# A change to a kernel

A Trainium2 kernel in Tile. Each change is traced through the code before it is run; then its result is given, and at the end why.

## The kernel

This version passes the check below. Parts that the changes do not touch are left out, as marked.

~~~python
import math
from contextlib import ExitStack
import concourse.bass as bass
import concourse.tile as tile
from concourse import mybir
from concourse._compat import with_exitstack
from concourse.masks import make_identity
F32 = mybir.dt.float32
BF16 = mybir.dt.bfloat16
I32 = mybir.dt.int32
AF = mybir.ActivationFunctionType
ALU = mybir.AluOpType
AX = mybir.AxisListType
PSUM = bass.MemoryType.PSUM
DRAM = bass.MemoryType.DRAM
P = 128
GN = 4
GE = 4
AHEAD = 3
TI = 18
TO = 17
UE = 9
EPS = 1e-5
SLOPE = 0.2
TOP_K = 2
CAPACITY_FACTOR = 1.25
@with_exitstack
def gnn_ffn_kernel(ctx: ExitStack, tc: tile.TileContext, x, src, dst, W, att_src, att_dst, bias,
                   g_gamma, g_beta, Wr, br, W1, b1, W2, b2, f_gamma, f_beta, out):
    nc = tc.nc
    N, D = x.shape
    E = src.shape[0]
    H, C = att_src.shape
    HC = H * C
    NX, _, F = W1.shape
    KD = D // P
    KF = F // P
    KH = HC // P
    C1 = C + 1
    MW = H * C1
    TW = MW + H
    NT = -(-N // P)
    NA = (NT + 1) * P
    groups = [list(range(t, min(t + GN, NT))) for t in range(0, NT, GN)]
    def rows(t):
        return min(P, N - t * P)
    ctx.enter_context(tc.manual_schedule())
    keep = ctx.enter_context(tc.tile_pool(name="keep", bufs=1))
    dram = ctx.enter_context(tc.tile_pool(name="dram", bufs=1, space=DRAM))
    table = dram.tile([N, TW], F32, name="table")
    target = dram.tile([N, 2 * H], F32, name="target")
    x1 = dram.tile([N, D], F32, name="x1")
    x1b = dram.tile([N, D], F32, name="x1b")
    acc = [dram.tile([NA, MW], F32, name=f"acc{i}") for i in range(2)]
    both = [dram.tile([D, N], F32, name=f"both{i}") for i in range(2)]
    def node_rows(t2d, ts, w):
        full = [t for t in ts if rows(t) == P]
        got = []
        if full:
            a = t2d[full[0] * P:(full[-1] + 1) * P, 0:w]
            got.append((P, 0, len(full), a.rearrange("(c p) d -> p c d", p=P)))
        if len(full) < len(ts):
            t = ts[-1]
            a = t2d[t * P:t * P + rows(t), 0:w]
            got.append((rows(t), len(full), len(ts), a.rearrange("(c p) d -> p c d", c=1)))
        return got
    def spans(ts):
        full = [t for t in ts if rows(t) == P]
        got = [(P, 0, len(full))] if full else []
        if len(full) < len(ts):
            got.append((rows(ts[-1]), len(full), len(ts)))
        return got
    def across(v, n):
        return bass.AP(tensor=v.tensor, offset=v.offset, ap=[[0, P], [1, n]])
    first = ExitStack()
    once = first.enter_context(tc.tile_pool(name="once", bufs=1))
    early = ExitStack()
    pa1 = early.enter_context(tc.tile_pool(name="pa1", bufs=1))
    W_sb = pa1.tile([P, KD, HC], F32, name="W_sb")
    nc.scalar.dma_start(W_sb, W.rearrange("(k p) f -> p k f", p=P))
    att_c = pa1.tile([P, 2, KH], F32, name="att_c")
    for s, att in enumerate((att_src, att_dst)):
        with nc.allow_non_contiguous_dma(reason="one value of each row"):
            nc.scalar.dma_start(att_c[:, s, :], bass.AP(tensor=att.tensor, offset=att.offset,
                                                        ap=[[1, P], [P, KH]]))
    def load_rows(pool, name, of, ts, bufs):
        got = pool.tile([P, GN, D], F32, name=name, bufs=bufs)
        for r, c0, c1, a in node_rows(of, ts, D):
            nc.sync.dma_start(got[:r, c0:c1, :], a)
        return got
    pa = early.enter_context(tc.tile_pool(name="pa", bufs=3))
    xg = {i: load_rows(pa, "xa", x, ts, 5) for i, ts in enumerate(groups[:4])}
    CE = -(-E // P)
    CE += -CE % 16
    NC_ = -(-E // CE)
    last_n = E - (NC_ - 1) * CE
    FAR = 2 * N + 2 * P
    drow_i = pa1.tile([P, CE], I32, name="drow_i")
    nc.gpsimd.memset(drow_i, FAR)
    srow_i = pa1.tile([P, CE], I32, name="srow_i")
# ... lines 101 to 110 left out
    ends_i = pa1.tile([P, 4], I32, name="ends_i")
# ... lines 112 to 121 left out
    for name, v in (("bias", bias), ("gg", g_gamma), ("gb", g_beta), ("fg", f_gamma), ("fb", f_beta)):
        vec[name] = keep.tile([P, D], F32, name=f"v_{name}")
        nc.sync.dma_start(vec[name], across(v, D))
    Wr_sb = keep.tile([P, KD, NX], F32, name="Wr_sb")
    nc.sync.dma_start(Wr_sb, Wr.rearrange("(k p) e -> p k e", p=P))
    br_sb = keep.tile([1, NX], F32, name="br_sb")
    nc.sync.dma_start(br_sb, br.rearrange("(o e) -> o e", o=1))
    b1_sb = keep.tile([NX, F], F32, name="b1_sb")
    nc.sync.dma_start(b1_sb, b1)
    b2_sb = keep.tile([NX, D], F32, name="b2_sb")
    nc.sync.dma_start(b2_sb, b2)
    ident = keep.tile([P, P], F32, name="ident")
    make_identity(nc, ident)
    i_pj = once.tile([P, P], I32, name="i_pj")
    nc.gpsimd.iota(i_pj, pattern=[[1, P]], base=0, channel_multiplier=-1)
    i_p = keep.tile([P, 1], I32, name="i_p")
    nc.gpsimd.iota(i_p, pattern=[[1, 1]], base=0, channel_multiplier=1)
    pcol = keep.tile([P, 1], F32, name="pcol")
    nc.vector.tensor_copy(pcol, i_p)
    eps = keep.tile([P, 1], F32, name="eps")
    nc.vector.memset(eps, EPS)
    ones_c = keep.tile([P, 1], F32, name="ones_c")
    nc.vector.memset(ones_c, 1.0)
    ones_r = keep.tile([1, P], F32, name="ones_r")
    nc.vector.memset(ones_r, 1.0)
    guess = keep.tile([1, TOP_K, NX], F32, name="guess")
    nc.vector.memset(guess, 0.0)
    earlier = keep.tile([1, NX, NX], F32, name="earlier")
    number = keep.tile([1, NX], F32, name="number")
    w1s = keep.tile([P, TOP_K, KD, F], F32, name="w1s")
    w2s = keep.tile([P, TOP_K, KF, D], F32, name="w2s")
    b1c = keep.tile([P, KF, TOP_K], F32, name="b1c")
    b2c = keep.tile([P, KD, TOP_K], F32, name="b2c")
    chosen = keep.tile([1, TOP_K + 1, NX], F32, name="chosen")
    def moments(pool, mv, ts, get):
        bn = pool.tile([P, GN, 6], F32, name="bn")
        for j, t in enumerate(ts):
            r = rows(t)
            nc.vector.bn_stats(bn[:r, j, :], get(j, r))
            nc.vector.bn_aggr(mv[:r, j, :], bn[:r, j, :])
    def inverse_std(pool, rstd, mv, ts):
        std = pool.tile([P, GN], F32, name="std")
        for r, c0, c1 in spans(ts):
            nc.scalar.activation(std[:r, c0:c1], mv[:r, c0:c1, 1], AF.Sqrt, bias=eps[:r])
            nc.vector.reciprocal(rstd[:r, c0:c1], std[:r, c0:c1])
    def norm_stats(pool, mv, rstd, ts, get):
        moments(pool, mv, ts, get)
        inverse_std(pool, rstd, mv, ts)
    ad_all = pa1.tile([P, NT, 2 * H], F32, name="ad_all")
    nc.gpsimd.memset(ad_all[:, NT - 1, :], 0.0)
    tg_all = once.tile([P, NT, 2 * H], F32, name="tg_all")
    t3_all = once.tile([P, NT, 6 * H + 1], BF16, name="t3_all")
    prow = once.tile([P, 1], F32, name="prow")
    nc.vector.tensor_scalar(prow, pcol, 1.0, None, op0=ALU.add)
    nc.gpsimd.tensor_copy(t3_all[:, :, 6 * H], prow.to_broadcast([P, NT]))
    psa = early.enter_context(tc.tile_pool(name="psa", bufs=2, space=PSUM))
    attbd = pa1.tile([P, KH, 2 * H], F32, name="attbd")
# ... lines 179 to 182 left out
    part = pa1.tile([P, P], F32, name="part")
    nc.vector.memset(part, 1.0 / D)
    p_m = psa.tile([P, 2, D], F32, name="pT")
# ... lines 186 to 189 left out
    WT = pa1.tile([P, KH, D], F32, name="WT")
    for k in range(KH):
        pw = psa.tile([P, 2, D], F32, name="pT")
# ... lines 193 to 195 left out
    WE = pa1.tile([P, KD, HC + 2 * H], F32, name="WE")
    nc.vector.tensor_copy(WE[:, :, :HC], W_sb)
    for d in range(KD):
        pw = psa.tile([P, 2, D], F32, name="pT")
# ... lines 200 to 202 left out
        nc.vector.tensor_copy(WE[:, d, HC:], pw[:, 0, :2 * H])
    pairs = [list(range(t, min(t + 2, NT))) for t in range(0, NT, 2)]
    PG = GN // 2
    tbs, xTs, stats = {}, {}, {}
    def row_stats(q):
        if q >= len(pairs):
            return
        g, ts = q // PG, groups[q // PG]
        if q % PG == 0:
            if g not in xg:
                xg[g] = load_rows(pa, "xa", x, ts, 5)
            stats[g] = (pa.tile([P, GN, 2], F32, name="mv", bufs=4),
                        pa.tile([P, GN], F32, name="rstd", bufs=4))
        mv = stats[g][0]
        bn = pa.tile([P, 2, 6], F32, name="bn")
        for i, t in enumerate(pairs[q]):
            r, j = rows(t), t % GN
            nc.vector.bn_stats(bn[:r, i, :], xg[g][:r, j, :])
            nc.vector.bn_aggr(mv[:r, j, :], bn[:r, i, :])
    def deviations(q):
        if 0 <= q < len(pairs) and pairs[q][-1] == groups[q // PG][-1]:
            mv, rstd = stats[q // PG]
            inverse_std(pa, rstd, mv, groups[q // PG])
    def transposed(q):
        if q >= len(pairs):
            return
        g = q // PG
        pT = psa.tile([P, 2, D], F32, name="pT")
        for i, t in enumerate(pairs[q]):
            r, j = rows(t), t % GN
            for d in range(KD):
                nc.tensor.transpose(pT[:, i, d * P:d * P + r], xg[g][:r, j, d * P:(d + 1) * P],
                                    ident[:r, :r])
        xTs[q] = pa.tile([P, 2, KD, P], F32, name="xT")
        pv = pT.rearrange("p i (d q) -> p i d q", d=KD)
        for r, c0, c1 in spans(pairs[q]):
            nc.scalar.copy(xTs[q][:, c0:c1, :, :r], pv[:, c0:c1, :, :r])
        if pairs[q][-1] == groups[g][-1]:
            del xg[g]
            if g + 5 < len(groups):
                xg[g + 5] = load_rows(pa, "xa", x, groups[g + 5], 5)
    def products(q):
        g, ts = q // PG, groups[q // PG]
        if q % PG == 0:
            tbs[g] = pa.tile([P, GN, TW], F32, name="tb")
        tb = tbs[g]
        ph = psa.tile([P, 2, 512], F32, name="ph")
        xT = xTs.pop(q)
        for i, t in enumerate(pairs[q]):
            r = rows(t)
            for d in range(KD):
                nc.tensor.matmul(ph[:r, i, :HC + 2 * H], xT[:, i, d, :r], WE[:, d, :],
                                 start=(d == 0), stop=(d == KD - 1))
        t0 = pairs[q][0]
        j0 = t0 % GN
        rstd = stats[g][1]
        for i, t in enumerate(pairs[q]):
            r, j = rows(t), t % GN
            nc.scalar.mul(tb[:r, j, :MW].rearrange("p (h c) -> p h c", h=H)[:, :, :C],
                          ph[:r, i, :HC].rearrange("p (h c) -> p h c", h=H), rstd[:r, j:j + 1])
            nc.scalar.mul(ad_all[:r, t, :], ph[:r, i, HC:HC + 2 * H], rstd[:r, j:j + 1])
        if pairs[q][-1] == ts[-1]:
            for r, c0, c1 in spans(ts):
                nc.gpsimd.memset(
                    tb[:r, c0:c1, :MW].rearrange("p t (h c) -> p t h c", h=H)[:, :, :, C], 1.0)
                nc.gpsimd.tensor_copy(tb[:r, c0:c1, MW:],
                                      ad_all[:r, ts[0] + c0:ts[0] + c1, :H])
            for r, c0, c1, a in node_rows(table, ts, TW):
                nc.sync.dma_start(a, tb[:r, c0:c1, :])
            del tbs[g], stats[g]
    def target_values(t0, t1):
        n = t1 - t0
        tg = tg_all[:, t0:t1, :]
        z = pa.tile([P, n, H], F32, name="z", bufs=1)
# ... lines 277 to 280 left out
        for i in range(3):
            part = t3_all[:, t0:t1, 2 * H * i:2 * H * (i + 1)]
            nc.vector.tensor_copy(part, left)
            if i < 2:
                rest = pa.tile([P, n, 2 * H], F32, name=f"rest{i}", bufs=1)
                nc.vector.tensor_sub(rest, left, part)
                left = rest
    def tables(others):
        steps = len(pairs)
        transposed(0)
        for q in range(4):
            row_stats(q)
            deviations(q - 1)
        done = 0
        for q in range(steps):
            deviations(q + 3)
            transposed(q + 1)
            products(q)
            row_stats(q + 4)
            next(others, None)
            at = pairs[q][0]
            if at - done >= NT // 3 and steps - q > 4:
                target_values(done, at)
                done = at
        for _ in others:
            pass
        target_values(done, NT)
    stat = keep.tile([P, NT, 3], F32, name="stat")
    mean = keep.tile([1, D], F32, name="mean")
    sm0 = keep.tile([1, D + 1], F32, name="sm0")
    def node_tiles(pool, ts, *sources):
        a = [pool.tile([P, GN, MW], F32, name=f"a{i}") for i in range(len(sources))]
        for a_s, a_d in zip(a, sources):
            for r, c0, c1, a_r in node_rows(a_d, ts, MW):
                nc.sync.dma_start(a_s[:r, c0:c1, :], a_r)
        xc = pool.tile([P, GN, D + 1], F32, name="xc")
        for r, c0, c1, a_r in node_rows(x, ts, D):
            nc.sync.dma_start(xc[:r, c0:c1, :D], a_r)
        return *a, xc
    def nodes(pool, pm, a0, xc, ts, parts=((0, NT),), pool1=None):
        t0 = ts[0]
        den = pool.tile([P, GN, H], F32, name="den")
# ... lines 323 to 327 left out
        o = (pool1 or pool).tile([P, GN, D], F32, name="o")
        ob = (pool1 or pool).tile([P, GN, D], F32, name="ob")
# ... lines 330 to 338 left out
        mv = pool.tile([P, GN, 2], F32, name="mvc")
        moments(pool, mv, ts, lambda j, r: ob[:r, j, :])
        yield
        rstd = pool.tile([P, GN], F32, name="rstdc")
        off = pool.tile([P, GN], F32, name="offc")
        inverse_std(pool, rstd, mv, ts)
        for r, c0, c1 in spans(ts):
            nc.vector.scalar_tensor_tensor(off[:r, c0:c1], mv[:r, c0:c1, 0], -1.0,
                                           rstd[:r, c0:c1], op0=ALU.mult, op1=ALU.mult)
        for j, t in enumerate(ts):
            r = rows(t)
            nc.scalar.activation(o[:r, j, :], ob[:r, j, :], AF.Identity, bias=off[:r, j:j + 1],
                                 scale=rstd[:r, j:j + 1])
        yield
        for r, c0, c1 in spans(ts):
# ... lines 354 to 359 left out
        mv2 = pool.tile([P, GN, 2], F32, name="mv2")
# ... lines 361 to 366 left out
        rstd2 = pool.tile([P, GN], F32, name="rstd2")
        inverse_std(pool, rstd2, mv2, ts)
        for r, c0, c1 in spans(ts):
# ... lines 370 to 372 left out
            nc.vector.scalar_tensor_tensor(stat[:r, t0 + c0:t0 + c1, 2], mv2[:r, c0:c1, 0], -1.0,
                                           rstd2[:r, c0:c1], op0=ALU.mult, op1=ALU.mult)
        for j, t in enumerate(ts):
            r = rows(t)
            nc.tensor.matmul(pm[-1], stat[:r, t, 1:2], xc[:r, j, :],
# ... lines 378 to 381 left out
        if t0 < parts[-1][0]:
            yield
            with_beta((pool1 or pool).tile([P, GN, D], F32, name="xb"), xc, ts)
    def with_beta(xb, xc, ts):
        for r, c0, c1 in spans(ts):
            nc.vector.tensor_add(xb[:r, c0:c1, :], xc[:r, c0:c1, :D],
                                 vec["fb"][:r, None, :].to_broadcast([r, c1 - c0, D]))
        for r, c0, c1, a in node_rows(x1b, ts, D):
            nc.sync.dma_start(a, xb[:r, c0:c1, :])
    def row_mean(to, sm, n):
        nc.vector.tensor_scalar(to, sm[:, :D], sm[:, D:], 1.0 / n, op0=ALU.subtract, op1=ALU.mult)
    def logits(p, pool, m, name):
# ... lines 394 to 397 left out
        mean_c = pool.tile([P, KD], F32, name=f"mean_c{name}")
# ... lines 399 to 405 left out
        lg = pool.tile([1, NX], F32, name=f"lg{name}")
        nc.vector.tensor_add(lg, p_lg, br_sb)
        return lg
    def best(pool, v, oh, name):
        vj = v[:, None, :].to_broadcast([1, NX, NX])
        ve = v[:, :, None].to_broadcast([1, NX, NX])
        gt, same, tied, ahead = (pool.tile([1, NX, NX], F32, name=f"{n}{name}")
# ... lines 413 to 418 left out
        rank = pool.tile([1, NX], F32, name=f"rank{name}")
# ... lines 420 to 422 left out
    CT = TI * P
    tiles_of = [TO] * (NT - 1) + [TI]
    src_c = once.tile([P, TI, NT], I32, name="src_c")
    wrow_d = dram.tile([NT, CT], BF16, name="wrow_d")
    jrow = once.tile([P, P], F32, name="jrow")
    in_order = once.tile([1, 1], I32, name="in_order")
    BITS = (N - 1).bit_length()
    assert BITS + 7 <= 24
    pq = early.enter_context(tc.tile_pool(name="pq", bufs=1))
    psq = early.enter_context(tc.tile_pool(name="psq", bufs=1, space=PSUM))
    def stretches():
        i_ej = pq.tile([1, NX, NX], I32, name="i_ej")
        nc.gpsimd.iota(i_ej, pattern=[[-1, NX], [1, NX]], base=0, channel_multiplier=0)
        i_e = pq.tile([1, NX], I32, name="i_e")
        nc.gpsimd.iota(i_e, pattern=[[1, NX]], base=0, channel_multiplier=0)
        p_few = psq.tile([P, 8], F32, name="p_few")
# ... lines 439 to 441 left out
        yield
        first_of = pq.tile([P, NT], I32, name="first_of")
        nc.gpsimd.iota(first_of, pattern=[[P, NT]], base=0, channel_multiplier=0)
        first_f = pq.tile([P, NT], F32, name="first_f")
        nc.vector.tensor_copy(first_f, first_of)
        tcol = pq.tile([P, 1], F32, name="tcol")
        nc.vector.tensor_scalar(tcol, pcol, float(P), None, op0=ALU.mult)
        yield
        ends = pq.tile([P, 4], F32, name="ends")
        nc.vector.tensor_copy(ends, ends_i)
        under = pq.tile([P, NT], F32, name="under")
        nc.vector.tensor_scalar(under, first_f, ends[:, 0:1], None, op0=ALU.is_lt)
        bound = pq.tile([P, 1], F32, name="bound")
        nc.vector.tensor_reduce(bound, under, AX.X, ALU.add)
        nc.vector.tensor_scalar(bound, bound, float(P), None, op0=ALU.mult)
        yield
        less = pq.tile([P, CE], F32, name="less")
        nc.vector.tensor_scalar(less, drow_i, bound, None, op0=ALU.is_lt)
        yield
        n_less = pq.tile([P, 1], F32, name="n_less")
        nc.vector.tensor_reduce(n_less, less, AX.X, ALU.add)
        yield
        here = pq.tile([P, NT], F32, name="here")
        nc.vector.tensor_scalar(here, first_f, bound, n_less, op0=ALU.is_equal, op1=ALU.mult)
        past = pq.tile([P, NT], F32, name="past")
        nc.vector.tensor_scalar(past, first_f, ends[:, 3:4], None, op0=ALU.is_gt)
        nc.vector.scalar_tensor_tensor(here, past, float(CE), here, op0=ALU.mult, op1=ALU.max)
        yield
# ... lines 470 to 473 left out
        start_i = pq.tile([P, 1], I32, name="start_i")
        nc.vector.tensor_scalar(start_i[:NT], p_first[:NT], float(E - CT), None, op0=ALU.min)
        drow2 = pq.tile([P, CT], I32, name="drow2")
        srow2 = pq.tile([P, CT], I32, name="srow2")
# ... lines 478 to 482 left out
        column = pq.tile([P, CT], I32, name="column")
        nc.gpsimd.iota(column, pattern=[[1, CT]], base=0, channel_multiplier=0)
        by_tile = pq.tile([P, 6], F32, name="by_tile")
        first_c, edges_c, nodes_c, rest_c, half_c, mid_c = (by_tile[:NT, i:i + 1] for i in range(6))
        after = pq.tile([P, 1], F32, name="after")
# ... lines 488 to 493 left out
        nc.vector.tensor_scalar(nodes_c, tcol[:NT], -1.0, float(N), op0=ALU.mult, op1=ALU.add)
        nc.vector.tensor_scalar(nodes_c, nodes_c, float(P), None, op0=ALU.min)
        nc.vector.tensor_sub(rest_c, edges_c, nodes_c)
        nc.vector.tensor_scalar(half_c, rest_c, -0.5, 0.5, op0=ALU.mult, op1=ALU.add)
# ... lines 498 to 500 left out
        bad = pq.tile([P, 4], F32, name="bad")
        reach = pq.tile([P, 1], F32, name="reach")
# ... lines 503 to 510 left out
        loop = pq.tile([P, CE], F32, name="loop")
# ... lines 512 to 521 left out
        place = pq.tile([P, CT], F32, name="place")
# ... lines 523 to 525 left out
        above = pq.tile([P, CT], I32, name="above")
        nc.vector.tensor_scalar(above[:NT], place[:NT], float(P - 1), float(1 << BITS),
                                op0=ALU.min, op1=ALU.mult)
        yield
        packed = pq.tile([P, CT], I32, name="packed")
        nc.vector.tensor_tensor(packed[:NT], above[:NT], srow2[:NT], ALU.add)
        yield
        for b in range(7):
# ... lines 534 to 536 left out
            nc.vector.copy_predicated(packed[:NT, :CT - step], above[:NT, step:],
                                      packed[:NT, step:])
            yield
        srow = pq.tile([P, CT], F32, name="srow")
        nc.gpsimd.tensor_copy(srow[:NT], packed[:NT])
        nc.scalar.activation(place[:NT], column[:NT], AF.Square, bias=mid_c)
        none = pq.tile([P, CT], I32, name="none")
# ... lines 544 to 548 left out
        wrow_b = pq.tile([P, CT], BF16, name="wrow_b")
# ... lines 550 to 552 left out
        for k0 in range(0, TI, 4):
            n = min(4, TI - k0)
            p_t = psq.tile([P, 4, P], F32, name="p_t")
            for k in range(n):
# ... lines 557 to 562 left out
        badt = pq.tile([P, 2], F32, name="badt")
        room = pq.tile([P, 1], F32, name="room")
# ... lines 565 to 574 left out
        counts = pq.tile([1, 6], F32, name="counts")
        nc.vector.tensor_copy(counts, p_bad)
        nc.vector.tensor_scalar(counts[:, 3:4], counts[:, 3:4], float(N), None, op0=ALU.not_equal)
        n_bad = pq.tile([1, 1], F32, name="n_bad")
# ... lines 579 to 582 left out
    ewc = keep.tile([P, 3 * TOP_K], F32, name="ewc")
    hit = keep.tile([1, 1], I32, name="hit")
    def route(pool, p0):
        def row(name, *shape):
            return pool.tile([1, *shape], F32, name=f"r_{name}", bufs=1)
        lg = yield from logits(p0, pool, mean, "")
        def softmax(v, name):
            mx, sh, ex, sm, rc, res = (row(f"{name}{i}", n)
                                       for i, n in enumerate((1, NX, NX, 1, 1, NX)))
            nc.vector.tensor_reduce(mx, v, AX.X, ALU.max)
            nc.vector.tensor_scalar(sh, v, mx, None, op0=ALU.subtract)
            yield
            nc.scalar.activation(ex, sh, AF.Exp)
            yield
            nc.vector.tensor_reduce(sm, ex, AX.X, ALU.add)
            nc.vector.reciprocal(rc, sm)
            nc.vector.tensor_scalar(res, ex, rc, None, op0=ALU.mult)
            return res
# ... lines 601 to 606 left out
        sc = row("sc", NX)
        nc.vector.tensor_scalar(sc, il, capacity, 1.0, op0=ALU.mult, op1=ALU.min)
        rs = row("rs", NX)
        nc.vector.tensor_mul(rs, rw, sc)
# ... lines 611 to 647 left out
    def by_tiles():
        AH = 2
        V = 6 * H + 1
        units = [(t, k0, min(UE, tiles_of[t] - k0)) for t in range(NT)
                 for k0 in range(0, tiles_of[t], UE)]
        with tc.tile_pool(name="pe", bufs=1) as pe, \
                tc.tile_pool(name="pcw", bufs=2) as pcw, tc.tile_pool(name="pco", bufs=1) as pco, \
                tc.tile_pool(name="psh", bufs=3, space=PSUM) as psh, \
                ExitStack() as st:
            of_edges = ExitStack()
            psc = of_edges.enter_context(tc.tile_pool(name="psc", bufs=1, space=PSUM))
            pw = of_edges.enter_context(tc.tile_pool(name="pw", bufs=2))
            pwg = of_edges.enter_context(tc.tile_pool(name="pwg", bufs=AH + 2))
            psa2 = of_edges.enter_context(tc.tile_pool(name="psa2", bufs=2, space=PSUM))
            psw = of_edges.enter_context(tc.tile_pool(name="psw", bufs=2, space=PSUM))
            pm = [psc.tile([1, D + 1], F32, name="pm")]
            LATE = groups[-2][0]
            parts = ((0, GN), (GN, LATE), (LATE, NT))
            got, wb, ohT, oh, ad, ms, po, group = {}, {}, {}, {}, {}, {}, {}, {}
            def gather(u):
                t, k0, n = u
                got[u] = pwg.tile([P, UE, TW], F32, name="rows_w")
                for k in range(n):
                    nc.gpsimd.indirect_dma_start(
                        out=got[u][:, k, :], out_offset=None, in_=table,
                        in_offset=bass.IndirectOffsetOnAxis(ap=src_c[:, k0 + k, t:t + 1], axis=0))
            def is_last(u):
                return u[1] + u[2] == tiles_of[u[0]]
            def tile_rows(t):
                if t < NT:
                    wb[t] = pw.tile([P, CT], BF16, name="wb")
                    c = tiles_of[t] * P
                    nc.sync.dma_start(wb[t][:, :c], wrow_d[t:t + 1, :c].to_broadcast([P, c]))
            def across_rows(u):
                t, k0, n = u
                ohT[u] = pw.tile([P, UE * P], BF16, name="ohT", bufs=3)
                nc.vector.tensor_scalar(ohT[u][:, :n * P], wb[t][:, k0 * P:(k0 + n) * P], pcol,
                                        None, op0=ALU.is_equal)
                if is_last(u):
                    del wb[t]
                    tile_rows(t + 2)
            def targets(u):
                t, k0, n = u
                ad[u] = psa2.tile([P, UE * (V + H)], F32, name="ad")
                for k in range(n):
                    nc.tensor.matmul(ad[u][:, k * V:(k + 1) * V], ohT[u][:, k * P:(k + 1) * P],
                                     t3_all[:, t, :], start=True, stop=True)
                del ohT[u]
            def values(u):
                return ad[u][:, :u[2] * V].rearrange("p (k v) -> p k v", v=V)
            def edge_weights(u):
                return ad[u][:, UE * V:UE * V + u[2] * H].rearrange("p (k h) -> p k h", h=H)
            def weights(u):
                n = u[2]
                rs, av = got[u][:, :n], values(u)
                adv = pw.tile([P, UE, 2 * H], F32, name="adv")[:, :n]
                nc.vector.tensor_reduce(
                    adv, av[:, :, :6 * H].rearrange("p k (s v) -> p k v s", s=3), AX.X, ALU.add)
                z, z2, z3 = (pw.tile([P, UE, H], F32, name=name)[:, :n]
                             for name in ("zw", "z2w", "z3w"))
                nc.vector.tensor_add(z, rs[:, :, MW:], adv[:, :, :H])
                nc.vector.scalar_tensor_tensor(z2, z, SLOPE, z, op0=ALU.mult, op1=ALU.max)
                nc.vector.tensor_sub(z3, z2, adv[:, :, H:])
                nc.scalar.activation(edge_weights(u), z3, AF.Exp)
            def edge_rows(u):
                n = u[2]
                oh[u] = pw.tile([P, UE, P], F32, name="oh")
                nc.vector.tensor_tensor(oh[u][:, :n], jrow[:, None, :].to_broadcast([P, n, P]),
                                        values(u)[:, :, 6 * H:].to_broadcast([P, n, P]),
                                        ALU.is_equal)
            def messages(u):
                n = u[2]
                ms[u] = pw.tile([P, UE, MW], F32, name="ms")
                nc.vector.tensor_tensor(
                    ms[u][:, :n].rearrange("p t (h c) -> p t h c", h=H),
                    got.pop(u)[:, :n, :MW].rearrange("p t (h c) -> p t h c", h=H),
                    edge_weights(u)[:, :, :, None].to_broadcast([P, n, H, C1]), ALU.mult)
                del ad[u]
            def sums(u):
                t, k0, n = u
                if k0 == 0:
                    po[t] = psw.tile([P, MW], F32, name="po_w")
                m, e = ms.pop(u), oh.pop(u)
                for k in range(n):
                    nc.tensor.matmul(po[t], e[:, k, :], m[:, k, :], start=(k0 + k == 0),
                                     stop=(k0 + k == tiles_of[t] - 1))
            def node_sums(t):
                j, r = t % GN, rows(t)
                a0 = group[t // GN][0]
                nc.vector.scalar_tensor_tensor(a0[:r, j, :], a0[:r, j, :], 2.0, po.pop(t)[:r],
                                               op0=ALU.mult, op1=ALU.add)
            def likely():
                nc.vector.tensor_copy(sm0, pm[-1])
                mean0 = pe.tile([1, D], F32, name="mean0")
                row_mean(mean0, sm0, GN * P)
                p = psh.tile([P, GN * P], F32, name="ph_e")
# ... lines 744 to 747 left out
                prod = pe.tile([1, TOP_K, NX], F32, name="prod_l")
                for k in range(TOP_K):
                    nc.vector.tensor_mul(prod[:, k, :], guess[:, k, :], number)
                which = pe.tile([1, TOP_K], F32, name="which")
                nc.vector.tensor_reduce(which, prod, AX.X, ALU.add)
                which_i = pe.tile([1, TOP_K], I32, name="which_i")
# ... lines 754 to 765 left out
            def experts(g):
                ts = groups[g]
                xe = load_rows(pe, "xe", x1, ts, 1)
                yield
                for j, t in enumerate(ts):
                    r = rows(t)
                    nc.scalar.activation(xe[:r, j, :], xe[:r, j, :], AF.Identity,
# ... lines 773 to 776 left out
                for d in range(KD):
                    pT.append(psh.tile([P, GN * P], F32, name="ph_e"))
                    for j, t in enumerate(ts):
                        r = rows(t)
                        nc.tensor.transpose(pT[d][:, j * P:j * P + r],
                                            xe[:r, j, d * P:(d + 1) * P], ident[:r, :r])
                yield
                xT = pe.tile([P, KD, GN * P], F32, name="xT_e", bufs=2)
                for d in range(KD):
                    nc.scalar.copy(xT[:, d, :n], pT[d][:, :n])
                hT = pe.tile([P, TOP_K * KF, GN * P], F32, name="hT_e")
                ph = {}
                def hidden(m):
                    k, c = divmod(m, KF)
                    ph[m] = psh.tile([P, GN * P], F32, name="ph_e")
                    for d in range(KD):
                        nc.tensor.matmul(ph[m][:, :n], w1s[:, k, d, c * P:(c + 1) * P],
                                         xT[:, d, :n], start=(d == 0), stop=(d == KD - 1))
                def gelu(m):
                    k, c = divmod(m, KF)
                    nc.scalar.activation(hT[:, m, :n], ph.pop(m)[:, :n], AF.Gelu,
                                         bias=b1c[:, c, k:k + 1])
# ... lines 799 to 804 left out
                for k in range(TOP_K):
                    y = pe.tile([P, KD, GN * P], F32, name=f"y{k}_e")
                    for d in range(KD):
                        py = psh.tile([P, GN * P], F32, name="ph_e")
# ... lines 809 to 816 left out
            def further(chains):
                return [c for c in chains if next(c, chains) is None]
            U = len(units)
# ... lines 820 to 827 left out
            EG = 7
            begun, free_at = 0, 0
            def forward(n):
# ... lines 831 to 837 left out
                if (sought is not None and sought not in running and free_at <= n <= U - 12
                        and begun < len(groups) and begun not in waiting
                        and begun not in with_nodes):
                    running.append(experts(begun))
                    begun, free_at = begun + 1, n + EG
            late = []
            waiting = set(range(len(groups)))
            for n in range(U + 2):
                if n + AH < U:
# ... lines 847 to 875 left out
            sm = pe.tile([1, D + 1], F32, name="sm")
            nc.vector.tensor_add(sm, sm0, pm[-1])
            of_edges.close()
            pf = st.enter_context(tc.tile_pool(name="pf", bufs=1))
            take = slots(pf)
            psm = st.enter_context(tc.tile_pool(name="psm", bufs=5, space=PSUM))
            ahead = [final_loads(take, i) for i in range(SLOTS)]
            pm.append(psm.tile([P, 2, D], F32, name="mix").rearrange("p a c -> p (a c)")[:1, :D + 1])
# ... lines 884 to 888 left out
            warm = pe.tile([P, 1], F32, name="warm")
# ... lines 890 to 892 left out
            p_r = psm.tile([P, 2, D], F32, name="mix")
            for _ in route(pe, p_r.rearrange("p a c -> p (a c)")):
                pass
            def others():
                for name, (xc, ts) in zip(("xb", "ob"), late):
                    with_beta(pco.tile([P, GN, D], F32, name=name), xc, ts)
                chains, g, n = [], begun, 0
                while chains or g < len(groups):
                    if g < len(groups) and n % EG == 0:
                        chains.append(experts(g))
                        g += 1
                    chains = further(chains)
                    n += 1
                    yield
# ... lines 907 to 911 left out
    def by_scatter():
        with tc.tile_pool(name="pb1", bufs=1) as pb1, tc.tile_pool(name="pbg", bufs=AHEAD + 2) as pbg, \
                tc.tile_pool(name="pb", bufs=2) as pb, \
                tc.tile_pool(name="pss", bufs=2, space=PSUM) as pss, \
                tc.tile_pool(name="pso", bufs=4, space=PSUM) as pso:
# ... lines 917 to 920 left out
            zero = pb1.tile([P, 9 * MW], F32, name="zero")
            nc.gpsimd.memset(zero, 0.0)
            acc1 = acc[1].rearrange("(p k) d -> p (k d)", p=P)
            for k in range(0, per, 9):
                n = min(9, per - k) * MW
                nc.scalar.dma_start(acc1[:, k * MW:k * MW + n], zero[:, :n])
            nc.scalar.dma_start(acc[0][N:N + P, :], zero[:, :MW])
            for ts in groups:
                tc0 = pb.tile([P, GN, MW], F32, name="tc0")
# ... lines 930 to 933 left out
            before = pb1.tile([P, P], F32, name="before")
            nc.vector.tensor_scalar(before, i_pj, 0.0, None, op0=ALU.is_lt)
            spare = pb1.tile([P, 1], F32, name="spare")
            nc.vector.tensor_scalar(spare, pcol, float(N), None, op0=ALU.add)
            TM = E // P
            ET = E - TM * P
            TA = TM + (1 if ET else 0)
            src_i = pb1.tile([P, TA], I32, name="src_g")
            dst_i = pb1.tile([P, TA], I32, name="dst_g")
# ... lines 943 to 947 left out
            dst_f = pb1.tile([P, TA], F32, name="dst_f")
            to_spare = pb1.tile([P, TA], F32, name="to_spare")
            for r, c0, c1 in ((P, 0, TM), (ET, TM, TA)):
                if r and c1 > c0:
                    nc.vector.tensor_copy(dst_f[:r, c0:c1], dst_i[:r, c0:c1])
                    nc.vector.tensor_scalar(to_spare[:r, c0:c1], dst_f[:r, c0:c1], -1.0, spare[:r],
                                            op0=ALU.mult, op1=ALU.add)
            egroups = [(P, list(range(t, min(t + GE, TM)))) for t in range(0, TM, GE)]
            if ET:
                egroups.append((ET, [TM]))
            got = {}
            def gather(g, k):
                r, ts = egroups[g]
                if k >= len(ts):
                    return
                if k == 0:
                    got[g] = (pbg.tile([P, GE, TW], F32, name="rows_s"),
                              pbg.tile([P, GE, 2 * H], F32, name="rows_t"))
                for to, table_, idx in ((got[g][0], table, src_i), (got[g][1], target, dst_i)):
                    nc.gpsimd.indirect_dma_start(
                        out=to[:r, k, :], out_offset=None, in_=table_,
                        in_offset=bass.IndirectOffsetOnAxis(ap=idx[:r, ts[k]:ts[k] + 1], axis=0))
            eq, where = {}, {}
            def equal_targets(g):
                r, ts = egroups[g]
                n, t0 = len(ts), ts[0]
                ps = pss.tile([P, GE, P], F32, name="ps")
                for k, t in enumerate(ts):
                    nc.tensor.transpose(ps[:, k, :r], dst_f[:r, t:t + 1].to_broadcast([r, P]),
                                        ident[:r, :r])
                eq[g] = pb.tile([P, GE, P], F32, name="eq", bufs=3)
# ... lines 979 to 981 left out
                eb = pb.tile([P, GE, P], F32, name="eb")
                nc.vector.tensor_tensor(eb[:r, :n, :r], eq[g][:r, :n, :r],
                                        before[:r, None, :r].to_broadcast([r, n, r]), ALU.mult)
                cnt = pb.tile([P, GE], F32, name="cnt")
                nc.vector.tensor_reduce(cnt[:r, :n], eb[:r, :n, :r], AX.X, ALU.add)
                off = pb.tile([P, GE], F32, name="off")
                nc.vector.scalar_tensor_tensor(off[:r, :n], cnt[:r, :n], 0.0,
                                               to_spare[:r, t0:t0 + n], op0=ALU.is_gt, op1=ALU.mult)
                where[g] = pb.tile([P, GE], I32, name="where", bufs=3)
                nc.vector.tensor_tensor(where[g][:r, :n], off[:r, :n], dst_f[:r, t0:t0 + n], ALU.add)
            sums = {}
            def messages(g):
                r, ts = egroups[g]
                n = len(ts)
                rs, rt = got.pop(g)
                z = pb.tile([P, GE, H], F32, name="ze")
                nc.vector.tensor_add(z[:r, :n], rs[:r, :n, MW:], rt[:r, :n, :H])
                z2 = pb.tile([P, GE, H], F32, name="z2")
                nc.vector.scalar_tensor_tensor(z2[:r, :n], z[:r, :n], SLOPE, z[:r, :n],
                                               op0=ALU.mult, op1=ALU.max)
                z3 = pb.tile([P, GE, H], F32, name="z3")
                nc.vector.tensor_sub(z3[:r, :n], z2[:r, :n], rt[:r, :n, H:])
                pe = pb.tile([P, GE, H], F32, name="pe")
                nc.scalar.activation(pe[:r, :n], z3[:r, :n], AF.Exp)
                ms = pb.tile([P, GE, MW], F32, name="ms")
# ... lines 1007 to 1010 left out
                sums[g] = pb.tile([P, GE, MW], F32, name="sums", bufs=3)
                e = eq.pop(g)
                for k in range(n):
                    po = pso.tile([P, MW], F32, name="po")
                    nc.tensor.matmul(po[:r], e[:r, k, :r], ms[:r, k, :], start=True, stop=True)
                    nc.scalar.copy(sums[g][:r, k, :], po[:r])
            def scatter(g, k):
                r, ts = egroups[g]
                if k >= len(ts):
                    return
                nc.gpsimd.indirect_dma_start(
                    out=acc[ts[k] % 2],
                    out_offset=bass.IndirectOffsetOnAxis(ap=where[g][:r, k:k + 1], axis=0),
                    in_=sums[g][:r, k, :], in_offset=None, compute_op=ALU.add)
            for g in range(min(AHEAD, len(egroups))):
                for k in range(GE):
                    gather(g, k)
            equal_targets(0)
            for g in range(len(egroups)):
                messages(g)
                if g + 1 < len(egroups):
                    equal_targets(g + 1)
                for k in range(GE):
                    if g + AHEAD < len(egroups):
                        gather(g + AHEAD, k)
                    scatter(g, k)
                del sums[g], where[g]
        with tc.tile_pool(name="pgc", bufs=2) as pgc, \
                tc.tile_pool(name="psg", bufs=1, space=PSUM) as psc:
            pm = psc.tile([1, D + 1], F32, name="pm")
# ... lines 1041 to 1046 left out
            sm = pgc.tile([1, D + 1], F32, name="sm")
            nc.vector.tensor_copy(sm, pm)
            row_mean(mean, sm, N)
            for _ in route(pgc, psc.tile([P, D], F32, name="p_r")):
                pass
        with tc.tile_pool(name="pg1", bufs=1) as pg1, tc.tile_pool(name="pgf", bufs=1) as pgf, \
                tc.tile_pool(name="psgh", bufs=3, space=PSUM) as psgh, \
                tc.tile_pool(name="psgm", bufs=5, space=PSUM) as psgm:
            general(pg1, slots(pgf), psgh, psgm)
    SLOTS = 7
    MIXED = 16
    def slots(pool):
        whole = pool.tile([P, 3, SLOTS, GN, D], F32, name="whole")
        taken = [0, 0, 0]
        def take(kind):
            taken[kind] += 1
            return whole[:, kind, taken[kind] % SLOTS]
        return take
    def fill(to, of, ts):
        for r, c0, c1, a in node_rows(of, ts, D):
            nc.sync.dma_start(to[:r, c0:c1, :], a)
        return to
    def both_rows(k, ts):
        c0 = ts[0] * P
        return both[k].rearrange("(d p) n -> p d n", p=P)[:, :, c0:c0 + sum(rows(t) for t in ts)]
    def general(pr, take, psh, psm):
        p_oh = psm.tile([P, 2, D], F32, name="mix")
# ... lines 1074 to 1076 left out
        ohc = pr.tile([NX, TOP_K + 1], F32, name="ohc")
        nc.vector.tensor_copy(ohc, p_oh[:NX, 0, :TOP_K + 1])
        wdc = pr.tile([NX, P], F32, name="wdc")
        nc.vector.tensor_copy(wdc, ohc[:, TOP_K:].to_broadcast([NX, P]))
        nc.tensor.matmul(p_oh[:, 1, :D], wdc, b2_sb, start=True, stop=True)
        b2w = pr.tile([P, D], F32, name="b2w")
        nc.vector.tensor_copy(b2w, p_oh[:, 1, :D])
        for w_s, w_d, kn in ((w1s, W1, KD), (w2s, W2, KF)):
            flat = w_d.rearrange("e r c -> (e r) c")
            for k in range(TOP_K):
                at = pr.tile([P, 1], F32, name="at")
                nc.vector.scalar_tensor_tensor(at, ewc[:, k:k + 1], float(kn * P), pcol,
                                               op0=ALU.mult, op1=ALU.add)
                for c in range(kn):
                    ix = pr.tile([P, 1], I32, name="ix")
# ... lines 1092 to 1098 left out
        p_b1 = psm.tile([P, 2, D], F32, name="mix")
# ... lines 1100 to 1104 left out
        def tokens(i):
            ts = groups[i]
            xd = fill(take(2), x1, ts)
            xf = take(0)
            for j, t in enumerate(ts):
                r = rows(t)
                nc.vector.tensor_scalar(xf[:r, j, :], xd[:r, j, :], stat[:r, t, 0:1],
# ... lines 1112 to 1114 left out
            for d in range(KD):
                pT = psm.tile([P, 2, D], F32, name="mix").rearrange("p a c -> p (a c)")
                for j, t in enumerate(ts):
                    r = rows(t)
                    nc.tensor.transpose(pT[:, j * P:j * P + r], xf[:r, j, d * P:(d + 1) * P],
# ... lines 1120 to 1127 left out
        for i, ts in enumerate(groups):
# ... lines 1129 to 1131 left out
            for k in range(TOP_K):
                for c in range(KF):
                    m = k * KF + c
                    ph = psh.tile([P, GN * P], F32, name="ph_e")
# ... lines 1136 to 1138 left out
                    nc.scalar.activation(hT[m // 2][:, m % 2, :n], ph[:, :n], AF.Gelu,
                                         bias=b1c[:, c, k:k + 1])
            if i + 1 < len(groups):
                tokens(i + 1)
            y = take(0)
            for j, t in enumerate(ts):
                r = rows(t)
                py = psh.tile([P, GN * P], F32, name="ph_e")
# ... lines 1147 to 1151 left out
            mv = pr.tile([P, GN, 2], F32, name="mvg")
            rstd = pr.tile([P, GN], F32, name="rstdg")
            norm_stats(pr, mv, rstd, ts, lambda j, r: y[:r, j, :])
            yn = take(0)
            for j, t in enumerate(ts):
# ... lines 1157 to 1168 left out
    def final_loads(take, i):
        if i >= len(groups):
            return None
        ts = groups[i]
        n = sum(rows(t) for t in ts)
        got = [take(k) for k in range(TOP_K)]
        for k in range(TOP_K):
            nc.sync.dma_start(wide(got[k])[:, :, :n], both_rows(k, ts))
        return *got, fill(take(TOP_K), x1b, ts)
    def wide(piece):
        return piece.rearrange("p (d a) c -> p d (a c)", d=KD)
    def weighted_sums(pe, take, psm, ahead, others):
        NG = len(groups)
        held = dict(enumerate(ahead))
        ps, mvs = {}, {}
        by = pe.tile([P, TOP_K, P], F32, name="by")
# ... lines 1185 to 1187 left out
        def scaled(i):
            if i < MIXED:
                n = sum(rows(t) for t in groups[i])
                u = wide(held[i][0])[:, :, :n]
                nc.scalar.mul(u, u, ewc[:, 2 * TOP_K:2 * TOP_K + 1])
        def weighed(i):
            if i < MIXED:
                n = sum(rows(t) for t in groups[i])
                u, v = (wide(piece)[:, :, :n] for piece in held[i][:2])
                nc.vector.scalar_tensor_tensor(v, v, ewc[:, 2 * TOP_K + 1:], u,
                                               op0=ALU.mult, op1=ALU.add)
        def transposed(i):
            if i >= NG:
                return
            u, v = (wide(piece) for piece in held[i][:2])
            ps[i] = [psm.tile([P, 2, D], F32, name="mix") for _ in range(0, len(groups[i]), 2)]
            for j, t in enumerate(groups[i]):
                r = rows(t)
                for d in range(KD):
                    to = ps[i][j // 2][:r, j % 2, d * P:(d + 1) * P]
                    c = slice(j * P, j * P + r)
                    if i < MIXED:
                        nc.tensor.transpose(to, v[:, d, c], ident)
                    else:
                        for k, of in enumerate((u, v)):
                            nc.tensor.matmul(to, of[:, d, c], by[:, k, :], start=(k == 0),
                                             stop=(k == TOP_K - 1))
        def statistics(i):
            if i >= NG:
                return
            mvs[i] = pe.tile([P, GN, 2], F32, name="mvf", bufs=3)
            moments(pe, mvs[i], groups[i], lambda j, r: ps[i][j // 2][:r, j % 2, :])
        def normed(i):
            p, mv = ps[i], mvs.pop(i)
            rstd, off = (pe.tile([P, GN], F32, name=name, bufs=3) for name in ("rstdf", "offf"))
            inverse_std(pe, rstd, mv, groups[i])
            for r, c0, c1 in spans(groups[i]):
                nc.vector.scalar_tensor_tensor(off[:r, c0:c1], mv[:r, c0:c1, 0], -1.0,
                                               rstd[:r, c0:c1], op0=ALU.mult, op1=ALU.mult)
            for j, t in enumerate(groups[i]):
                r = rows(t)
                nc.scalar.activation(p[j // 2][:r, j % 2, :], p[j // 2][:r, j % 2, :], AF.Identity,
                                     bias=off[:r, j:j + 1], scale=rstd[:r, j:j + 1])
        def stored(i):
            s, _, xb = held.pop(i)
            p = ps.pop(i)
            for r, c0, c1 in spans(groups[i]):
                for c in range(c0, c1, 2):
                    e = min(c + 2, c1)
                    nc.vector.tensor_mul(s[:r, c:e, :], p[c // 2][:r, c % 2:c % 2 + e - c, :],
                                         vec["fg"][:r, None, :].to_broadcast([r, e - c, D]))
                nc.vector.tensor_add(s[:r, c0:c1, :], s[:r, c0:c1, :], xb[:r, c0:c1, :])
            for r, c0, c1, a in node_rows(out, groups[i], D):
                nc.sync.dma_start(a, s[:r, c0:c1, :])
# ... lines 1242 to 1265 left out
_INS = ['x', 'src', 'dst', 'L0_gnn_W', 'L0_gnn_att_src', 'L0_gnn_att_dst', 'L0_gnn_bias',
        'L0_gnn_ln_gamma', 'L0_gnn_ln_beta', 'L0_ffn_Wr', 'L0_ffn_br', 'L0_ffn_W1', 'L0_ffn_b1',
        'L0_ffn_W2', 'L0_ffn_b2', 'L0_ffn_gamma', 'L0_ffn_beta']
def kernel(**inputs):
# ... lines 1270 to 1276 left out
    for name in _INS:
        a = _np.ascontiguousarray(inputs[name])
        arrays[f"in_{name}_dram"] = a
        args.append(nc.dram_tensor(f"in_{name}_dram", a.shape, _mybir.dt.from_np(a.dtype), kind="ExternalInput").ap())
    shape = arrays["in_x_dram"].shape
    args.append(nc.dram_tensor("out_0_dram", shape, _mybir.dt.float32, kind="ExternalOutput").ap())
# ... lines 1283 to 1287 left out
~~~

## The check

Each version is built for the chip and then run in the instruction-level simulator with its race detector on. The run must end, and the outputs must be finite and agree with the reference within bounds. A version can fail by a data race, a semaphore race, a deadlock, NaN or inf, wrong values, a read of memory that it has not written, or a refusal by the build. The simulator fills memory that was never written with NaN and refuses most reads of bytes that still belong to an earlier tile. Tile gives a tile its slot at its first write; tiles of one tag take their slots in the order in which the code first writes them, while other ready work may be reordered; a deadlock over slots is found when the kernel is built. The race detector takes semaphore waits and drains, with what follows from them, as order. Queue order serves between TensorE's matmuls and transposes, except in the row-tile case below; on another engine it does not order a compute instruction's write after an earlier compute instruction's read, whatever the distance. It also counts as data races, when nothing orders them, two engines on one PSUM bank and 32-partition quadrant, reads included; two matmuls from different row tiles of one tiling mode into one bank and quadrant; and two Pool instructions in which different Q7 cores both read or both write the same 16 partitions, the cores being counted from each operand's start partition. A wait on an engine's compute instruction covers its earlier compute instructions. Most reads of SBUF or PSUM bytes last written under another tensor's name are refused, padding included.

## Change 1, to the kernel above

~~~diff
--- before.py
+++ after.py
@@ -89,7 +89,8 @@
             nc.sync.dma_start(got[:r, c0:c1, :], a)
         return got
     pa = early.enter_context(tc.tile_pool(name="pa", bufs=3))
-    xg = {i: load_rows(pa, "xa", x, ts, 5) for i, ts in enumerate(groups[:4])}
+    XG = 6
+    xg = {i: load_rows(pa, "xa", x, ts, XG) for i, ts in enumerate(groups[:4])}
     CE = -(-E // P)
     CE += -CE % 16
     NC_ = -(-E // CE)
@@ -130,6 +131,8 @@
     nc.sync.dma_start(b1_sb, b1)
     b2_sb = keep.tile([NX, D], F32, name="b2_sb")
     nc.sync.dma_start(b2_sb, b2)
+    for i in range(4, min(XG, len(groups))):
+        xg[i] = load_rows(pa, "xa", x, groups[i], XG)
     ident = keep.tile([P, P], F32, name="ident")
     make_identity(nc, ident)
     i_pj = once.tile([P, P], I32, name="i_pj")
@@ -210,9 +213,9 @@
         g, ts = q // PG, groups[q // PG]
         if q % PG == 0:
             if g not in xg:
-                xg[g] = load_rows(pa, "xa", x, ts, 5)
-            stats[g] = (pa.tile([P, GN, 2], F32, name="mv", bufs=4),
-                        pa.tile([P, GN], F32, name="rstd", bufs=4))
+                xg[g] = load_rows(pa, "xa", x, ts, XG)
+            stats[g] = (pa.tile([P, GN, 2], F32, name="mv", bufs=5),
+                        pa.tile([P, GN], F32, name="rstd", bufs=5))
         mv = stats[g][0]
         bn = pa.tile([P, 2, 6], F32, name="bn")
         for i, t in enumerate(pairs[q]):
@@ -239,8 +242,8 @@
             nc.scalar.copy(xTs[q][:, c0:c1, :, :r], pv[:, c0:c1, :, :r])
         if pairs[q][-1] == groups[g][-1]:
             del xg[g]
-            if g + 5 < len(groups):
-                xg[g + 5] = load_rows(pa, "xa", x, groups[g + 5], 5)
+            if g + XG < len(groups):
+                xg[g + 5] = load_rows(pa, "xa", x, groups[g + XG], XG)
     def products(q):
         g, ts = q // PG, groups[q // PG]
         if q % PG == 0:
@@ -288,15 +291,15 @@
     def tables(others):
         steps = len(pairs)
         transposed(0)
-        for q in range(4):
+        for q in range(6):
             row_stats(q)
-            deviations(q - 1)
+            deviations(q - 2)
         done = 0
         for q in range(steps):
-            deviations(q + 3)
+            deviations(q + 4)
             transposed(q + 1)
             products(q)
-            row_stats(q + 4)
+            row_stats(q + 6)
             next(others, None)
             at = pairs[q][0]
             if at - done >= NT // 3 and steps - q > 4:
@@ -439,7 +442,6 @@
         nc.vector.tensor_scalar(jrow, i_pj, prow, None, op0=ALU.add)
         nc.vector.tensor_scalar(earlier, i_ej, 0.0, None, op0=ALU.is_lt)
         nc.vector.tensor_copy(number, i_e)
-        yield
         first_of = pq.tile([P, NT], I32, name="first_of")
         nc.gpsimd.iota(first_of, pattern=[[P, NT]], base=0, channel_multiplier=0)
         first_f = pq.tile([P, NT], F32, name="first_f")
@@ -454,10 +456,8 @@
         bound = pq.tile([P, 1], F32, name="bound")
         nc.vector.tensor_reduce(bound, under, AX.X, ALU.add)
         nc.vector.tensor_scalar(bound, bound, float(P), None, op0=ALU.mult)
-        yield
         less = pq.tile([P, CE], F32, name="less")
         nc.vector.tensor_scalar(less, drow_i, bound, None, op0=ALU.is_lt)
-        yield
         n_less = pq.tile([P, 1], F32, name="n_less")
         nc.vector.tensor_reduce(n_less, less, AX.X, ALU.add)
         yield
@@ -466,7 +466,6 @@
         past = pq.tile([P, NT], F32, name="past")
         nc.vector.tensor_scalar(past, first_f, ends[:, 3:4], None, op0=ALU.is_gt)
         nc.vector.scalar_tensor_tensor(here, past, float(CE), here, op0=ALU.mult, op1=ALU.max)
-        yield
         p_first, p_next, p_bad = p_few[:, 0:1], p_few[:, 1:2], p_few[:1, 2:8]
         nc.tensor.matmul(p_first[:NT], here, ones_c, start=True, stop=True)
         nc.tensor.matmul(p_next[:NT - 1], here[:, 1:], ones_c, start=True, stop=True)
@@ -534,6 +533,7 @@
             step = 1 << b
             nc.vector.tensor_scalar(above[:NT], packed[:NT], 1 << (BITS + b), None,
                                     op0=ALU.bitwise_and)
+            yield
             nc.vector.copy_predicated(packed[:NT, :CT - step], above[:NT, step:],
                                       packed[:NT, step:])
             yield
~~~

### Trace

1. The diff, hunk by hunk.
- `XG = 6` replaces the literal 5 as `bufs` of tag `xa` in pool `pa` (SBUF). Groups 0..3 are loaded first.
- After `b2_sb`, `xg[i]` is loaded for i = 4, 5 on the sync queue.
- `row_stats`: the fallback load uses `XG`; `mv` and `rstd` go from 4 to 5 slots.
- `transposed`: the guard is `g + XG`, the rows are `groups[g + XG]`, and the dictionary key is `g + 5`.
- `tables`: prologue of 6 `row_stats`, `deviations(q - 2)`; in the loop `deviations(q + 4)` and `row_stats(q + 6)`.
- `stretches`: four `yield`s removed before the `p_few` matmuls, and one added between `bitwise_and` and `copy_predicated`.

2. Space. One `xa` slot is GN*D*4 = 16*D bytes per partition, and the new `mv` and `rstd` slots are tiny. `D` is not printed. PSUM tiles `[P, 2, D]` suggest D = 256, which makes the growth about 4 KiB. The total cannot be formed from the printed lines.

3. Slots of `mv` and `rstd`. At even q = 2g, `row_stats(q + 6)` creates `stats[g + 3]` while g, g+1 and g+2 are live: four of five slots. At odd q, `products` deletes `stats[g]` before `row_stats`. The prologue creates stats 0, 1, 2. No slot cycle appears.

4. Is `rstd` written before `products` reads it? The prologue calls deviations(-2) to deviations(3); the acting ones are 1 (group 0) at q = 3 and 3 (group 1) at q = 5. Row statistics up to pair 5 exist by then. In the loop, `deviations(5)` comes at q = 1 with pair 5 done in the prologue. `deviations(7)` comes at q = 3, and `row_stats(7)` ran at q = 1. In general `row_stats(q + 4)` ran at iteration q - 2. `products(2g)` reads `rstd` of g, whose `deviations(2g + 1)` ran at iteration 2g - 3. This closes by the call order.

5. Yields in `stretches`. Moving a yield changes only which table instructions fall between two `stretches` instructions. `above` is written whole and then read by `copy_predicated` with the same tile object across the new yield, and Tile adds the waits. `for _ in others: pass` still runs the generator to its end. Between `here` and the matmuls, the same tiles are read after the same writes. Some lines are left out, and nothing printed there breaks.

6. The `xa` dictionary. Is the key `g + 5` consistent with `groups[g + XG]`? Before the loop, `xg` holds 0..5, each with its own group. `transposed(1)`, at q = 0, ends group 0: `del xg[0]`, then `xg[5] = load_rows(..., groups[6], 6)`. Key 5 existed with group 5's rows and is replaced by group 6's rows. The tile of group 5 is never read.

7. Middle trips. `transposed(3)`, g = 1: `xg[6]` receives `groups[7]`. Generally, key k >= 5 holds group k + 1. When `row_stats(10)` runs, `g not in xg` is false for g = 5, so there is no reload. `bn_stats` and `transpose` on `xg[5][:r, j]` therefore use rows of tiles 24..27 where tiles 20..23 are meant. `products` writes the result to `node_rows(table, ts, TW)` with `ts` of group 5. Table rows 2560..3071 then hold the features of nodes 3072..3583: finite but wrong, provided there are at least 7 groups. `MIXED = 16` with the branch `if i < MIXED ... else` points to more than 16 groups.

8. Does the slot order hang? The load of group 6 is the seventh `xa` tile. Tile 0's readers are `row_stats(0..1)` and `transposed(0..1)`, all earlier in the code. Later loads find a slot likewise, since group 5's tile has no readers and one fewer useful tile is live. No cycle is found.

9. The last trips. Let G be the number of groups. The guard `g + 6 < G` lets g run to G - 7, so key G - 2 receives `groups[G - 1]`, the last group. `load_rows` fills only what `node_rows` yields for that group: full tiles on 128 partitions, and a short last tile on `rows(t)` partitions. The readers at g = G - 2 use `groups[G - 2]`, four full tiles, r = 128, j = 0..3.

10. Is the last group short? N is not printed. `nc.gpsimd.memset(ad_all[:, NT - 1, :], 0.0)` is useful only if the last tile has fewer than 128 rows, and `nodes_c` takes the minimum of P and N - tP. A short last tile is therefore likely. With N = 10000 as a trial value: NT = 79, G = 20, group 19 = [76, 77, 78], rows(78) = 16. Key 18 then holds j = 0, 1 full, j = 2 on 16 partitions, and j = 3 unwritten.

11. Follow that trial. `row_stats(37)` runs at q = 31, with pairs[37] = [74, 75], j = 2 and 3, r = 128. `nc.vector.bn_stats(bn[:r, i, :], xg[g][:r, j, :])` reads partitions 16..127 of j = 2 and all of j = 3. No DMA of this tile wrote them. The slot is reused from a tile that held an earlier full group, so the bytes still belong to that tile. The simulator refuses such a read. Even if NT were a multiple of 4, a short last tile leaves partitions unwritten at j = 3 with the same result.

12. Correction to step 9 for group G - 1 itself: key G - 1 is never filled by `transposed`, so `row_stats` loads it properly through the fallback. Only keys 5 to G - 2 are wrong.

13. Weighing. The mislabelled key is certain on every schedule. Its wrong values would be seen only when outputs are compared after the run. The read of stale bytes in the next-to-last group occurs during the table phase, well before any output exists, and stops the run there. It depends on a short last tile, which the `ad_all` memset strongly suggests; with N a multiple of 512 only wrong values would remain. The forecast is a refused read of another tile's bytes, with wrong values as the alternative.

Verdict before the run: it reads memory that it has not written, or goes out of bounds (chance of passing: 2 in 100).

### Result

The version read memory that it had not written, or went out of bounds.

~~~text
RuntimeError: Attempt to read data for sbuf tensor xa_1370 (id: 266) accessed memory that's potentially conflicting with
  - xa_1001 (line 87, id: 206)
~~~

## Trying a fix

Steps 6, 9 and 11 found it: the key `g + 5` files `groups[g + XG]` one group too low. `xa_1370` (id 266) is likely the short last group's tile, read as a full one over bytes of `xa_1001` (line 87, id 206). The key must follow `XG`.

~~~diff
--- before.py
+++ after.py
@@ -244,5 +244,5 @@
             del xg[g]
             if g + XG < len(groups):
-                xg[g + 5] = load_rows(pa, "xa", x, groups[g + XG], XG)
+                xg[g + XG] = load_rows(pa, "xa", x, groups[g + XG], XG)
     def products(q):
         g, ts = q // PG, groups[q // PG]
~~~

Keys 0 to 5 are loaded before the loop, and each later key now gets its own group when group g - 6 ends, before its first `row_stats`. Every reader then uses the rows its load wrote. Six live `xa` tiles fit six slots, and four live `mv` and `rstd` tiles fit five. The space total rests on left-out lines, but the failing version was built with the same pools. A pass is expected. Chance of passing: 93 in 100.

The patched version passed the check.

The run confirms that the key was the fault and that no other one stopped this version. The patched version was not run on a chip. The patch cures the fault: every key names its own group, no wait is added, and the loads six groups ahead stay. Nothing is given up, and the printed code shows no second line with this slip. The moved yields and the larger `mv` and `rstd` counts were not tested alone.

## Why change 1 failed

`load_rows` writes only the rows and columns that its group has, and what it leaves unwritten in the slot still belongs to the slot's earlier tile; the check's rules refuse most reads there, that of `bn_stats` among them. Before the change, guard, key, `groups` index and `bufs` all used 5, so each key held its own group.

A chip would be harmed too (not run): the code gives table rows of groups 5 to G - 2 the next group's features, and part of the last of these would be computed from old bytes.

The trace in hindsight. Steps 6, 7, 9 and 11 decided it: key against group, the last guarded trip, then the narrower write.

One statement is false. Step 13: "It depends on a short last tile". A last group of fewer than four tiles, all full, also leaves j = 3 unwritten; only N a multiple of 512 avoids it, as that same step says.

N = 10000 was a trial value. Its numbers recount: NT 79, G 20, rows(78) = 16, `row_stats(37)` at q = 31.

The result settles that the last group is not four full tiles. The space sum left open in step 2 and the slot order of step 8 did not stop the build. The wrong values named as the alternative share the same line, and the patched version has neither. Step 5 left unseen lines open; the patched version has the yields placed just as the failing version has them.

To carry over. When a literal lookahead becomes a named constant, check that guard, dictionary key, loaded index and `bufs` all changed together. Then run the last guarded trip, where a short group can sit under a full group's key.
